# A change to a kernel

A Trainium2 kernel in raw Bass. Each change is traced through the code before it is run; then its result is given, and at the end why.

## The inputs

From the reference program:

~~~python
kernel_name = 'mk_early_fusion_d2_tok_img768_r4_3024fa'
~~~

The reference program's inputs, by name, type and shape:

~~~text
x: float32 [16, 3, 128, 128]
txt: float32 [16, 32, 192]
L0_tok_ln_weight: float32 [3840]
L0_tok_ln_bias: float32 [3840]
L0_tok_proj_weight: float32 [192, 3840]
L0_tok_proj_bias: float32 [192]
L0_attn_W_reduce: float32 [192, 96]
L0_attn_b_reduce: float32 [96]
L0_attn_W_qkv: float32 [96, 288]
L0_attn_b_qkv: float32 [288]
L0_attn_W_proj: float32 [96, 192]
L0_attn_b_proj: float32 [192]
L0_ffn_w_router: float32 [192, 8]
L0_ffn_wi: float32 [8, 192, 768]
L0_ffn_wo: float32 [8, 768, 192]
L1_attn_w_qkv: float32 [576, 192]
L1_attn_w_proj: float32 [192, 192]
L1_attn_b_proj: float32 [192]
L1_ffn_slot_params: float32 [192, 8, 4]
L1_ffn_scale: float32 []
L1_ffn_W_down: float32 [8, 192, 24]
L1_ffn_b_down: float32 [8, 24]
L1_ffn_W_up: float32 [8, 24, 192]
L1_ffn_b_up: float32 [8, 192]
~~~

## The kernel

This version passes the check below. Parts that the changes do not touch are left out, as marked.

~~~python
from contextlib import ExitStack
import concourse.bass as bass
from concourse import mybir
ALU = mybir.AluOpType
ACT = mybir.ActivationFunctionType
F32 = mybir.dt.float32
AX_X = mybir.AxisListType.X
B, C, IMG, PATCH = 16, 3, 128, 16
SIDE = IMG // PATCH
IMG_TOK = SIDE * SIDE
TXT_TOK = 32
N = IMG_TOK + TXT_TOK
D = 192
HD = D // 2
PAIRS = B // 2
# ... lines 16 to 28 left out
E, F = 8, 768
# ... lines 30 to 33 left out
SLOTS = PAIRS * CAP
NS, PS_, HS = 8, 4, 24
NP = NS * PS_
LN_EPS = 1e-5
# ... lines 38 to 40 left out
CONSTS = [("ident", 128), ("ones", 128), ("tri", 96), ("l1mask", 96), ("iota", CAP), ("vmask", 32),
          ("upmask", 2 * NS), ("rev", E), ("mult", KT), ("headmask", GRP)]
# ... lines 43 to 47 left out
def build(nc, xin, xhalo, txt, wtok, wtok2, lnw, lnb, tokbias, consts, wred, bred, wqkv0, bqkv0, wproj0, bproj0,
          wrouter, wi, wo, wq1, wkv1, wproj1, bproj1, slots, lscale, wdown, bdown, wup, bup, out):
    with ExitStack() as ctx:
        def sb(name, shape, dt=F32):
            return ctx.enter_context(nc.sbuf_tensor("sb_" + name, shape, dt))
        sems = {}
        def sem(name):
            if name not in sems:
                sems[name] = ctx.enter_context(nc.semaphore(name))
            return sems[name]
# ... lines 58 to 64 left out
        shared = sb("w_tok_e_out", [128, PAIRS * E // 2, D])
        w_tok = shared[:, 0:W_TILES]
        w_tok2 = sb("w_tok2", [HALO2, D])
        ln_w = sb("ln_w", [128, W_TILES + 1])
        ln_b = sb("ln_b", [128, W_TILES + 1])
        shared2 = sb("tok_xeT", [128, 2 * E * PAIRS * CAP])
        nx = 2 * KT * 128
        x_k = shared2[:, 0:nx].rearrange("k (q t n) -> k q t n", q=2, t=KT)
        x_sq = shared2[:, nx:2 * nx].rearrange("k (q t n) -> k q t n", q=2, t=KT)
        w_eff = shared2[:, 2 * nx:2 * nx + KT * (D + 1)].rearrange("k (t n) -> k t n", t=KT)
        tok_bias = sb("tok_bias", [128, D])
        bias_row = sb("bias_row", [128, D])
# ... lines 77 to 83 stand in the diff
        b_qkv0 = sb("b_qkv0", [C1, 3])
        w_proj0 = sb("w_proj0", [C1, D])
# ... lines 86 to 93 stand in the diff
        xrT = sb("xrT", [C1, 2, 2 * N])
        xr_rep = sb("xr_rep", [C1, 2, 2 * SEGS, GRP, SEG])
        qT = sb("qT", [C1, 2, 2, SEGS, PADSEG])
        k_exp = sb("k_exp", [C1, 2, GRP, 2 * N])
        smax = sb("smax", [128, 2, NGRP, 2 * GRP])
        ssum = sb("ssum", [128, 2, NGRP, 2 * GRP])
        oT = sb("oT", [C1, 2, 2 * N])
        shared4 = sb("hidT_attn", [128, 2 * FT * SLOTS])
        v_exp = shared4[0:GRP * SEG, 0:1536].rearrange("k (q p s c) -> k q p s c", q=2, p=2, s=SEGS)
        prob = shared4[:, 1536:1536 + 1152].rearrange("t (q g p k) -> t q g p k", q=2, g=NGRP, p=2)
        probT = shared4[0:GRP * SEG, 2688:2688 + 1536].rearrange("k (q p g t) -> k q p g t", q=2, p=2, g=NGRP)
        w_router = sb("w_router", [HD, 2, E])
# ... lines 106 to 117 left out
        xeT = shared2[0:HD].rearrange("k (a e g c) -> k a e g c", a=2, e=E, g=PAIRS)
# ... lines 119 to 121 left out
        e_out = shared[:].rearrange("s (g e) d -> s g e d", g=PAIRS)
# ... lines 123 to 136 left out
        slot_s = sb("slot_s", [HD, 6, 2 * PS_])
# ... lines 138 to 144 left out
        soft_st = sb("soft_rows_stat", [N, 12, 4])
# ... lines 146 to 161 left out
        def flip(dst, src):
            rows = src.shape[0]
            return nc.tensor.transpose(dst, src, ident[0:rows, 0:rows])
        block = ctx.enter_context(nc.Block())
        @block.sync
        def _(sp):
# ... lines 168 to 178 left out
            for dst, src in [(w_red[:], wred), (b_red[:], bred), (w_qkv0[:], wqkv0), (b_qkv0[:], bqkv0),
                             (w_proj0[:], wproj0), (b_proj0[:], bproj0.partition_broadcast(N)),
                             (w_router[:], wrouter)]:
                sp.dma_start(dst, src).then_inc(sem("attn0_in"), 16)
            with sp.Fori(1, PAIRS // 2) as i:
# ... lines 184 to 187 left out
            for dst, src in [(w_q1[:], wq1), (w_kv1[:], wkv1), (w_proj1[:], wproj1),
                             (b_proj1[:], bproj1.partition_broadcast(N)), (slot_raw[:], slots),
                             (l_scale[:], lscale.partition_broadcast(HD)), (w_down[:], wdown), (b_down[:], bdown),
                             (w_up[:], wup), (b_up[:], bup)]:
                sp.dma_start(dst, src).then_inc(sem("layer1_in"), 16)
            with sp.Fori(0, E // 2) as i:
                for q in range(2):
                    sp.wait_ge(sem("eo_ps"), i * 4 + 2 * q + 2)
                    sp.dma_start(wi_sl[:, q], wi[bass.ds(i * 2 + q, 1)]).then_inc(sem(f"wexp_in{q}"), 16)
                    sp.dma_start(wo_sl[:, q], wo[bass.ds(i * 2 + q, 1)]).then_inc(sem(f"wexp_in{q}"), 16)
            out_v = out.rearrange("b t d -> t b d")
            for b in range(0, B, 4):
                sp.wait_ge(sem("y_added"), b + 4)
                sp.dma_start(out_v[:, b:b + 4], h[:, b:b + 4]).then_inc(sem("stored"), 16)
# ... lines 202 to 207 stand in the diff
            gp.memset(h_all[:, 0:4], 0.0).then_inc(sem("pads_zero"), 1)
            gp.memset(h_all[:, B + 4:B + 8], 0.0).then_inc(sem("pads_zero"), 1)
# ... lines 210 to 225 stand in the diff
                    gp.wait_ge(sem("disp_ps"), i * 4 + 2 * q + 2)
                    if q == 0:
# ... lines 228 to 240 stand in the diff
            pe.sem_inc(sem("eo_ps"), 4)
            pe.sem_inc(sem("b_h"), 2)
            pe.wait_ge(sem("lnwb_in"), 32)
            for t in range(W_TILES):
                if t in W_CHUNKS:
                    pe.wait_ge(sem(f"wtok_in{W_CHUNKS.index(t)}"), 16)
                nc.tensor.matmul(PS[:, 0, 0:D], ln_b[:, t:t + 1].to_broadcast([128, 128]), w_tok[:, t],
                                 start=(t == 0), stop=False)
            pe.wait_ge(sem("wtok2_in"), 16)
            nc.tensor.matmul(PS[:, 0, 0:D], ln_b[0:HALO2, W_TILES:W_TILES + 1].to_broadcast([HALO2, 128]), w_tok2[:],
                             start=False, stop=True).then_inc(sem("bias_row_ps"), 1)
            pe.wait_ge(sem("cst_in"), 16)
# ... lines 253 to 258 left out
            with pe.Fori(0, PAIRS // 2) as i:
                for q in range(2):
# ... lines 261 to 267 left out
                    for t in range(KT):
                        rows = 128 if t < KT - 1 else HALO2
                        mm = nc.tensor.matmul(PS[:, 2 + q, 200:201], x_sq[0:rows, q, t], const("mult")[0:rows, t:t + 1],
# ... lines 271 to 292 left out
            with pe.Fori(0, B // 4) as i:
# ... lines 294 to 312 left out
                pe.wait_ge(sem("r_mv"), i * 4 + 4)
# ... lines 314 to 366 left out
            for k, p, terms in [(0, 0, [(tri, first[:, 0])]),
# ... lines 368 to 371 left out
                dst = PS[0:N, 3, (k * 2 + p) * PAIRS * E:(k * 2 + p + 1) * PAIRS * E]
                for j, (lhs, rhs) in enumerate(terms):
                    if (k, p, j) == (1, 0, 2):
                        pe.wait_ge(sem("r_choice"), 2)
                    mm = nc.tensor.matmul(dst, lhs, rhs, start=(j == 0), stop=(j == len(terms) - 1))
            mm.then_inc(sem("r_count_ps"), 1)
            with pe.Fori(0, PAIRS // 2) as i:
# ... lines 379 to 388 left out
            pe.wait_ge(sem("xeT"), 2 * PAIRS + 4)
            with pe.Fori(0, E // 2) as i:
                for q in range(2):
# ... lines 392 to 399 left out
                    for half in range(2):
                        pe.wait_ge(sem("e_out"), i * 8 + 4 * q + 2 * half + 2)
                        for gp_ in range(2):
                            for f in range(FT):
                                if half == 0 and gp_ == 0:
                                    pe.wait_ge(sem("hidT"), i * 2 * FT + q * FT + f + 3)
                                for z in range(2):
                                    g = half * 4 + gp_ * 2 + z
                                    mm = nc.tensor.matmul(PS[64 * z:64 * z + CAP, 2 + half, gp_ * D:(gp_ + 1) * D],
# ... lines 409 to 486 left out
            with pe.Fori(0, LAST) as i:
# ... lines 488 to 563 left out
                if j > 0:
                    soft_hidden(j - 1)
                soft_inputs(j)
            soft_hidden(3)
            pe.wait_ge(sem("s_hidm"), 2)
            for j in range(3):
                slot_outputs(j)
            for b in range(4):
                token_outputs(b)
            pe.wait_ge(sem("s_hidm"), 4)
            slot_outputs(3)
            for b in range(4, B):
# ... lines 576 to 614 stand in the diff
                    nc.scalar.copy(xnT[:, q].rearrange("k a t -> k (a t)"), PS[0:HD, 4 * q + 3, 0:4 * N]
                                   ).then_inc(sem("r_xnT"), 1)
                for q in range(2):
                    act.wait_ge(sem("r_logit_ps"), i * 2 + q + 1)
                    nc.scalar.copy(logits_all[:, bass.ds(i * 4 + 2 * q, 2), :],
                                   PS[0:N, 4 * q + 3, 4 * N:4 * N + 2 * E].rearrange("t (p e) -> t p e", p=2)
                                   ).then_inc(sem("r_logit"), 1)
            with act.Fori(0, B // 4) as i:
                for q in range(2):
                    act.wait_ge(sem("a_xnT_ps"), i * 2 + q + 1)
                    nc.scalar.copy(xnT[:, q].rearrange("k a t -> k (a t)"), PS[0:HD, 4 * q, 0:4 * N]).then_inc(sem("a_xnT"), 1)
                for q in range(2):
                    act.wait_ge(sem("a_xr_ps"), i * 2 + q + 1)
                    nc.scalar.activation(xrT[:, q], PS[0:C1, 4 * q + 1, 0:2 * N], ACT.Identity, bias=b_red[:]
                                         ).then_inc(sem("a_xrT"), 1)
                for q in range(2):
# ... lines 631 to 637 stand in the diff
                                         PS[0:C1, 4 * q, 0:2 * N].rearrange("c (p s t) -> c p s t", p=2, s=SEGS),
                                         ACT.Identity, bias=b_qkv0[:, 0:1]).then_inc(sem("a_qT"), 1)
                for q in range(2):
# ... lines 641 to 647 stand in the diff
                        nc.scalar.copy(probT[:, q, p].rearrange("k g t -> k (g t)"),
                                       PS[0:GRP * SEG, 4 * q + (0 if p else 3), 0:NGRP * 128]).then_inc(sem("a_probT"), 1)
                for q in range(2):
# ... lines 651 to 659 stand in the diff
                for q in range(2):
                    for dh in range(2):
                        act.wait_ge(sem("disp_ps"), i * 4 + 2 * q + dh + 5)
# ... lines 663 to 670 stand in the diff
                        act.wait_ge(sem("hid_ps"), i * 2 * FT + q * FT + f + 1)
                        if f == 0:
                            act.wait_ge(sem("eo_ps"), i * 4 + 2 * q + 2)
                        nc.scalar.activation(hidT[:, q, f], PS[:, f % 2, 0:SLOTS], ACT.Relu).then_inc(sem("hidT"), 1)
            def drain_comb(i):
                for q in range(2):
                    for p in range(2):
# ... lines 678 to 686 stand in the diff
                    nc.scalar.copy(xnT[:, q].rearrange("k a t -> k (a t)"), PS[0:HD, 4 * q + 3, 0:4 * N]
                                   ).then_inc(sem("b_xnT"), 1)
            def drain_keys(i):
                for q in range(2):
                    for p in range(2):
                        act.wait_ge(sem("b_kv"), i * 4 + 2 * q + p + 1)
                        nc.scalar.activation(abs_k[:, q, p], PS[0:N, 4 * q + p, 0:D], ACT.Abs).then_inc(sem("b_absk"), 1)
                    act.wait_ge(sem("b_q_ps"), i * 2 + q + 1)
                    nc.scalar.copy(q1T[:, q].rearrange("k a t -> k (a t)"), PS[0:HD, 4 * q + 2, 0:4 * N]).then_inc(sem("b_q1T"), 1)
            def drain_outputs(i):
                for q in range(2):
# ... lines 698 to 706 stand in the diff
                    act.wait_ge(sem("s_xt_ps"), j)
                nc.scalar.copy(dsp[:], PS[0:N, 5, 0:128]).then_inc(sem("s_dsp"), 1)
                act.wait_ge(sem("s_cmbT_ps"), j + 1)
                nc.scalar.copy(cmbT[:, j], PS[:, 6, 0:N]).then_inc(sem("s_cmbT"), 1)
            def soft_drain_inputs(j):
                act.wait_ge(sem("s_xt_ps"), j + 1)
# ... lines 713 to 738 stand in the diff
                if j > 1:
                    act.wait_ge(sem("s_dsp_ps"), j - 1)
                nc.scalar.activation(dspT[:, j % 2], PS[:, 4, 0:N], ACT.Exp, bias=d_st[:, 0:1],
                                     accum_out=d_st[:, 1:2]).then_inc(sem("s_dexp"), 1)
                act.wait_ge(sem("s_csub"), j + 1)
                nc.scalar.activation(cmb[:, j % 2], cmb[:, j % 2], ACT.Exp).then_inc(sem("s_cexp"), 1)
                if j > 0:
                    soft_drain_inputs(j - 1)
            def soft_gelu(part):
                a, b = DONE[part]
                act.wait_ge(sem("s_hid_ps"), b)
                for mh in range(2):
                    nc.scalar.activation(hidS[:, mh, a * 128:b * 128], PS[0:HD, (1, 7)[mh], a * 128:b * 128], ACT.Gelu,
                                         bias=b_down[:, mh:mh + 1]).then_inc(sem("s_gelu"), 1)
            soft_drain(3)
            soft_gelu(0)
            soft_drain_inputs(3)
# ... lines 756 to 772 stand in the diff
            for t in range(KT - 1):
                shifts = range(5 * t, 5 * t + 5) if t < KT_IN else range(5 * t, 5 * t + 1)
                for k in shifts:
                    if k > 0 and k in W_CHUNKS:
                        ve.wait_ge(sem(f"wtok_in{W_CHUNKS.index(k)}"), 16)
                    dst = w_eff[:, t, 0:D]
                    if k == shifts[0]:
                        ins = ve.tensor_scalar(dst, w_tok[:, k], ln_w[:, k:k + 1], None, ALU.mult)
                    else:
                        ve.wait_ge(sem("fold"), n)
                        ins = ve.scalar_tensor_tensor(dst, w_tok[:, k], ln_w[:, k:k + 1], dst, ALU.mult, ALU.add)
                    if k == shifts[-1]:
                        ins.then_inc(sem("w_eff"), 1)
                    else:
                        ins.then_inc(sem("fold"), 1)
                        n += 1
            ve.wait_ge(sem("wtok2_in"), 16)
            ve.tensor_scalar(w_eff[0:HALO2, KT - 1, 0:D], w_tok2[:], ln_w[0:HALO2, W_TILES:W_TILES + 1], None,
                             ALU.mult).then_inc(sem("w_eff"), 1)
            ve.wait_ge(sem("bias_row_ps"), 1)
            ve.wait_ge(sem("tokbias_in"), 16)
            ve.tensor_tensor(bias_row[:], PS[:, 0, 0:D], tok_bias[:], ALU.add).then_inc(sem("bias_row"), 1)
            ve.wait_ge(sem("col_sum_ps"), 1)
            ve.tensor_copy(col_sum[:], PS[:, 1, 0:D]).then_inc(sem("bias_row"), 1)
# ... lines 797 to 803 stand in the diff
                    ve.tensor_scalar(st[:, 0:1], ps[:, D:D + 1], -1.0 / PATCH_DIM, None, ALU.mult).then_inc(sem("tok_m"), 1)
                    ve.tensor_scalar(st[:, 1:2], ps[:, 200:201], 1.0 / PATCH_DIM, None, ALU.mult).then_inc(sem("tok_m"), 1)
                    ve.wait_ge(sem("tok_m"), i * 6 + q * 3 + 2)
                    ve.tensor_tensor(st[:, 2:3], st[:, 0:1], st[:, 0:1], ALU.mult).then_inc(sem("tok_m"), 1)
                    ve.wait_ge(sem("tok_m"), i * 6 + q * 3 + 3)
# ... lines 809 to 816 stand in the diff
                        ve.scalar_tensor_tensor(h[0:IMG_TOK, bass.ds(i * 4 + 2 * q + p, 1), :].rearrange("t b d -> t (b d)"),
                                                tok_mid[rows], st[rows, 9:10], bias_row[rows], ALU.mult, ALU.add
                                                ).then_inc(sem("h_tok"), 1)
            def moments(i, np_, name, base, per, at=4):
                stand(ve)
                for p in range(np_):
                    ve.bn_stats(stat6[:, p], h_all[:, bass.ds(i * np_ + (at + p), 1), :].rearrange("t b d -> t (b d)")
                                ).then_inc(sem("stat6"), 1)
                for p in range(np_):
                    ve.wait_ge(sem("stat6"), i * per + (base + p + 1))
                    stand(ve)
                    ve.bn_aggr(mv[:, p], stat6[:, p]).then_inc(sem(name + "_mv"), 1)
            def normalize(i, np_, name, dst, scale, at=4):
# ... lines 830 to 846 stand in the diff
            hm = const("headmask", C1).unsqueeze(2).to_broadcast([C1, GRP, 2 * N])
# ... lines 848 to 861 stand in the diff
                route_moments(i)
                for q in range(2):
                    ve.wait_ge(sem("a_qk_ps"), i * 2 + q + 1)
                    ve.scalar_tensor_tensor(k_exp[:, q], PS[0:C1, 4 * q, 2 * N:4 * N].unsqueeze(1).to_broadcast([C1, GRP, 2 * N]),
                                            b_qkv0[:, 1:2], hm, ALU.add, ALU.mult).then_inc(sem("a_kexp"), 1)
                route_norm(i)
                for q in range(2):
                    for p in range(2):
                        ve.wait_ge(sem("a_v_ps"), i * 4 + 2 * q + p + 1)
                        ve.tensor_tensor(v_exp[:, q, p].rearrange("k s (g c) -> k (s g) c", g=NGRP),
                                         PS[0:GRP * SEG, 4 * q + 2 + p, 0:SEGS * C1].rearrange("k (a c) -> k a c", c=32),
                                         vm.unsqueeze(1).to_broadcast([GRP * SEG, SEGS * NGRP, 32]), ALU.mult
# ... lines 874 to 883 left out
                for q in range(2):
                    pr = prob[:, q].rearrange("q g p (h k) -> q g (p h) k", k=SEG)
                    ve.wait_ge(sem("a_exp"), i * 2 + q + 1)
                    ve.tensor_reduce(ssum[:, q], pr, AX_X, ALU.add).then_inc(sem("a_sum"), 1)
# ... lines 888 to 890 left out
                    ve.tensor_tensor(pr, pr, ssum[:, q].unsqueeze(3).to_broadcast(every_key), ALU.mult
                                     ).then_inc(sem("a_prob"), 1)
                ve.wait_ge(sem("a_xnT_ps"), i * 2 + 2)
                norm_rest(i + 1)
                for q in range(2):
                    ve.wait_ge(sem("a_proj_ps"), i * 2 + q + 1)
                    ve.wait_ge(sem("h_biased"), i * 4 + 4)
                    hp = h[:, bass.ds(i * 4 + 2 * q, 2), :]
                    ve.tensor_tensor(hp, hp, PS[0:N, 4 * q + 2, 0:2 * D].rearrange("t (p d) -> t p d", p=2), ALU.add
                                     ).then_inc(sem("a_h"), 1)
                ve.wait_ge(sem("r_kept"), i + 1)
                ve.wait_ge(sem("r_xnT_ps"), i * 2 + 2)
# ... lines 903 to 909 stand in the diff
            def then(ins):
                step[0] += 1
                ins.then_inc(sem("r_step"), 1)
                ve.wait_ge(sem("r_step"), step[0])
            rev = const("rev", N).unsqueeze(1).to_broadcast([N, B, E])
            ve.wait_ge(sem("r_logit"), PAIRS + 2)
            then(ve.tensor_reduce(r_top[:, 0], logits[:], AX_X, ALU.max))
            ve.tensor_tensor(r_e[:, 0], logits[:], wide(r_top[:, 0]), ALU.subtract).then_inc(sem("r_shift"), 1)
            def pick(src, best, tmp, dst):
                then(ve.tensor_tensor(tmp, src, wide(best), ALU.is_equal))
                then(ve.tensor_tensor(tmp, tmp, rev, ALU.mult))
                then(ve.tensor_reduce(r_top[:, 1], tmp, AX_X, ALU.max))
                return ve.tensor_tensor(dst, tmp, wide(r_top[:, 1]), ALU.is_equal)
            pick(logits[:], r_top[:, 0], r_e[:, 5], r_e[:, 2]).then_inc(sem("r_first"), 1)
            ve.wait_ge(sem("r_first"), 1)
            then(ve.scalar_tensor_tensor(r_e[:, 3], r_e[:, 2], -3e38, logits[:], ALU.mult, ALU.add))
# ... lines 926 to 929 left out
            then(ve.tensor_reduce(r_top[:, 3], r_e[:, 1], AX_X, ALU.add))
            then(ve.reciprocal(r_top[:, 4], r_top[:, 3]))
            then(ve.tensor_tensor(r_e[:, 0], r_e[:, 1], wide(r_top[:, 4]), ALU.mult))
            then(ve.tensor_tensor(r_e[:, 5], r_e[:, 2], r_e[:, 4], ALU.add))
            then(ve.tensor_tensor(gate_of[:], r_e[:, 0], r_e[:, 5], ALU.mult))
            ve.wait_ge(sem("r_count_ps"), 1)
            count = PS[0:N, 3, 0:4 * PAIRS * E].rearrange("t (k p g e) -> t k g p e", k=2, p=2, g=PAIRS)
            four = lambda x: x.rearrange("t (g p) e -> t g p e", p=2)
            then(ve.tensor_tensor(four(r_e[:, 0]), four(r_e[:, 2]), count[:, 0], ALU.mult))
            then(ve.tensor_tensor(four(r_e[:, 1]), four(r_e[:, 4]), count[:, 1], ALU.mult))
            then(ve.scalar_tensor_tensor(slot_of[:], r_e[:, 0], -1.0, r_e[:, 1], ALU.add, ALU.add))
            iota = const("iota", N).unsqueeze(1).to_broadcast([N, E, CAP])
            def place(b):
                return slot_of[:, bass.ds(b, 1), :].rearrange("t b e -> t (b e)").unsqueeze(2).to_broadcast([N, E, CAP])
            with ve.Fori(0, PAIRS // 2) as i:
                for q in range(2):
                    ve.wait_ge(sem("disp_ps"), i * 4 + 2 * q + 2)
                    for p in range(2):
                        ve.tensor_tensor(onehot[:, q, p].rearrange("t (e c) -> t e c", e=E), iota,
                                         place(i * 4 + (2 * q + p)), ALU.is_equal).then_inc(sem("onehot"), 1)
            ve.wait_ge(sem("layer1_in"), 16 * 10)
            ve.tensor_tensor(slot_sq[:], slot_raw[:], slot_raw[:], ALU.mult).then_inc(sem("slot_step"), 1)
            ve.wait_ge(sem("slot_step"), 1)
            ve.tensor_reduce(slot_s[:, 3].rearrange("k (a s) -> k a s", a=2),
# ... lines 954 to 961 stand in the diff
            ve.wait_ge(sem("slot_step"), 4)
            ve.reciprocal(slot_s[:, 2], slot_s[:, 1]).then_inc(sem("slot_step"), 1)
            ve.wait_ge(sem("slot_step"), 5)
            ve.tensor_scalar(slot_s[:, 5], slot_s[:, 2], l_scale[:], None, ALU.mult).then_inc(sem("slot_step"), 1)
            ve.wait_ge(sem("slot_step"), 6)
            for a in range(2):
                ve.tensor_tensor(slot_n[:, a].rearrange("k (n s) -> k n s", n=NS),
                                 slot_raw[:, a].rearrange("k (n s) -> k n s", n=NS),
                                 slot_s[:, 5, a * PS_:(a + 1) * PS_].unsqueeze(1).to_broadcast([HD, NS, PS_]), ALU.mult
                                 ).then_inc(sem("slot_n"), 1)
            ve.wait_ge(sem("pads_zero"), 5)
            def build_comb(i):
                for q in range(2):
                    for p in range(2):
# ... lines 976 to 980 left out
                        ve.tensor_tensor(cm, cm, g, ALU.mult).then_inc(sem("comb"), 1)
            build_comb(0)
            ve.wait_ge(sem("pads_zero"), 4)
            with ve.Fori(0, E // 2) as i:
                for q in range(2):
                    for half in range(2):
                        ve.wait_ge(sem("eo_ps"), i * 4 + 2 * q + half + 5)
                        for z in range(2):
                            ve.tensor_copy(
                                e_out[64 * q:64 * q + CAP, half * 4 + z:half * 4 + z + 3:2, bass.ds(i, 1)].rearrange("s g e d -> s g (e d)"),
                                PS[64 * z:64 * z + CAP, 2 + half, 0:2 * D].rearrange("s (g d) -> s g d", g=2)
                            ).then_inc(sem("e_out"), 1)
            ve.wait_ge(sem("layer1_in"), 16 * 10)
            l1m = const("l1mask", HD)
            ve.wait_ge(sem("pads_zero"), 5)
            def add_combined(i):
                for q in range(2):
                    ve.wait_ge(sem("moe_ps"), i * 2 + q + 1)
                    hp = h[:, bass.ds(i * 4 + 2 * q, 2), :]
                    ve.tensor_tensor(hp, hp, PS[0:N, 4 * q + 2, 0:2 * D].rearrange("t (p d) -> t p d", p=2), ALU.add
# ... lines 1001 to 1008 stand in the diff
                    for p in range(2):
                        ve.wait_ge(sem("b_kv_ps"), i * 4 + 2 * q + p + 1)
                        ve.tensor_copy(kv1[:, q, p], PS[0:N, 4 * q + p, 0:2 * D]).then_inc(sem("b_kv"), 1)
                for q in range(2):
                    dn = den[:, q]
                    c = i * 12 + 6 * q
                    ve.wait_ge(sem("b_q1T"), i * 2 + q + 1)
                    for mh in range(2):
                        ve.tensor_reduce(dn[:, 0].rearrange("k (p a) -> k a p", a=2)[:, mh],
                                         q1T[:, q, mh].rearrange("k (p t) -> k p t", p=2), AX_X, ALU.add,
                                         apply_absolute_value=True).then_inc(sem("b_den"), 1)
# ... lines 1020 to 1027 left out
                    ve.tensor_tensor(dn[:, 5], dn[:, 3], dn[:, 4], ALU.mult).then_inc(sem("b_den"), 1)
                    ve.wait_ge(sem("b_den"), c + 6)
                    for p in range(2):
                        for mh in range(2):
                            j = p * 2 + mh
                            ve.scalar_tensor_tensor(kv_bd[:, q, p, mh], PS[0:HD, 4 * q + 3, j * HD:(j + 1) * HD],
                                                    dn[:, 5, j:j + 1], l1m, ALU.mult, ALU.mult).then_inc(sem("b_kvbd"), 1)
            def add_projected(i):
                for q in range(2):
                    ve.wait_ge(sem("b_proj_ps"), i * 2 + q + 1)
                    ve.wait_ge(sem("h_biased"), i * 4 + (B + 4))
                    hp = h[:, bass.ds(i * 4 + 2 * q, 2), :]
                    ve.tensor_tensor(hp, hp, PS[0:N, 4 * q + 1, 0:2 * D].rearrange("t (p d) -> t p d", p=2), ALU.add
                                     ).then_inc(sem("b_h"), 1)
            def soft_rows(j):
                ve.wait_ge(sem("b_h"), 2 * j + 4)
                moments(j, 4, "s", 3 * B + 8, 4)
                ve.wait_ge(sem("s_mv"), j * 4 + 4)
# ... lines 1046 to 1054 stand in the diff
                tick(ve.tensor_tensor(soft_st[:, 6], mv[:, :, 1], soft_st[:, 3], ALU.mult), 1)
                tick(ve.scalar_tensor_tensor(soft_st[:, 7], soft_st[:, 6], float(D) ** 0.5, soft_st[:, 2], ALU.mult, ALU.mult), 2)
                tick(ve.tensor_scalar(soft_st[:, 8], soft_st[:, 7], L2_EPS, None, ALU.add), 3)
                tick(ve.reciprocal(soft_st[:, 9], soft_st[:, 8]), 4)
                tick(ve.tensor_tensor(soft_st[:, 10], soft_st[:, 9], soft_st[:, 2], ALU.mult), 5)
                normalize(j, 4, "s_xs", xs[:, j], soft_st[:, 10])
            def soft_weights(j):
                log = PS[0:N, 0, 0:4 * NP].rearrange("t (p n) -> t p n", p=4)
                ve.wait_ge(sem("s_log_ps"), j + 1)
                ve.tensor_reduce(c_st[:, 0], log, AX_X, ALU.max).then_inc(sem("s_soft"), 1)
                ve.wait_ge(sem("s_soft"), j * 4 + 1)
                if j > 1:
                    ve.wait_ge(sem("s_cmbT_ps"), j - 1)
                ve.tensor_tensor(cmb[:, j % 2], log, c_st[:, 0].unsqueeze(2).to_broadcast([N, 4, NP]), ALU.subtract
                                 ).then_inc(sem("s_csub"), 1)
                ve.wait_ge(sem("s_logT_ps"), j + 1)
                ve.tensor_reduce(d_st[:, 0:1], PS[:, 4, 0:N], AX_X, ALU.max, negate=True).then_inc(sem("s_dmax"), 1)
                ve.wait_ge(sem("s_dexp"), j + 1)
                ve.reciprocal(d_st[:, 2:3], d_st[:, 1:2]).then_inc(sem("s_soft"), 1)
                ve.wait_ge(sem("s_soft"), j * 4 + 2)
                ve.tensor_scalar(dspT[:, j % 2], dspT[:, j % 2], d_st[:, 2:3], None, ALU.mult).then_inc(sem("s_dspT"), 1)
                ve.wait_ge(sem("s_cexp"), j + 1)
                ve.tensor_reduce(c_st[:, 1], cmb[:, j % 2], AX_X, ALU.add).then_inc(sem("s_soft"), 1)
                ve.wait_ge(sem("s_soft"), j * 4 + 3)
                ve.reciprocal(c_st[:, 2], c_st[:, 1]).then_inc(sem("s_soft"), 1)
                ve.wait_ge(sem("s_soft"), j * 4 + 4)
# ... lines 1081 to 1087 stand in the diff
                build_comb(i + 1)
                linear_middle(i)
                add_combined(i + 1)
                add_projected(i)
            soft_rows(0)
            linear_middle(LAST)
            soft_rows(1)
            add_projected(LAST)
            for j in range(4):
                soft_weights(j)
                if j < 2:
                    soft_rows(j + 2)
            upm = const("upmask", HD)
            def keep_own(part):
                a, b = DONE[part]
                for mh in range(2):
# ... lines 1104 to 1106 left out
                    ve.tensor_tensor(hv, hv, own, ALU.mult).then_inc(sem("s_hidm"), 1)
            def add_up_bias(j):
                ve.wait_ge(sem("s_yt_ps"), j + 1)
                ve.tensor_tensor(y_t[:, j], PS[:, 2 + j % 2, 0:D], b_up[:], ALU.add).then_inc(sem("s_yt"), 1)
            def add_soft(b):
                ve.wait_ge(sem("s_y_ps"), b + 1)
                ve.tensor_tensor(h[:, b], h[:, b], PS[0:N, Y_BANK[b % 4], 0:D], ALU.add).then_inc(sem("y_added"), 1)
# ... lines 1114 to 1122 left out
def constants():
# ... lines 1124 to 1140 left out
    c["mult"] = m.T
    c["headmask"] = ((r[:C1, None] % 32) // HDIM0 == r[None, :GRP])
    out = np.zeros((128, CONST_W), np.float32)
    for name, (a, w) in CONST_AT.items():
        out[:c[name].shape[0], a:a + w] = c[name]
# ... lines 1146 to 1149 left out
def kernel(**inputs):
# ... lines 1151 to 1162 left out
    xin = allk[:(KT - 1) * 128].reshape(KT - 1, 128, PAIRS, 128).transpose(2, 1, 0, 3)
    xhalo = allk[(KT - 1) * 128:].reshape(HALO2, PAIRS, 128).transpose(1, 0, 2)
    def fold(t):
        t = t.reshape(-1, P, P, 5, C).transpose(3, 4, 1, 2, 0)
        win = np.zeros((5, C, P + 2, P + 2, t.shape[-1]), np.float32)
# ... lines 1168 to 1202 left out
    for name, a in arrays.items():
        a = np.ascontiguousarray(a)
        feeds[f"in_{name}"] = a
        args[name] = nc.dram_tensor(f"in_{name}", a.shape, F32, kind="ExternalInput").ap()
# ... lines 1207 to 1210 left out
~~~

## The check

Each version is built for the chip and then run in the instruction-level simulator with its race detector on. The run must end, and the outputs must be finite and agree with the reference within bounds. A version can fail by a data race, a semaphore race, a deadlock, NaN or inf, wrong values, a read of memory that it has not written, or a refusal by the build. The simulator fills memory that was never written with NaN and refuses most reads of bytes that still belong to an earlier tile. The race detector takes semaphore waits and drains, with what follows from them, as order. Queue order serves between TensorE's matmuls and transposes, except in the row-tile case below; on another engine it does not order a compute instruction's write after an earlier compute instruction's read, whatever the distance. It also counts as data races, when nothing orders them, two engines on one PSUM bank and 32-partition quadrant, reads included; two matmuls from different row tiles of one tiling mode into one bank and quadrant; and two Pool instructions in which different Q7 cores both read or both write the same 16 partitions, the cores being counted from each operand's start partition. A wait on an engine's compute instruction covers its earlier compute instructions. Most reads of SBUF or PSUM bytes last written under another tensor's name are refused, padding included.

## Change 1, to the kernel above

~~~diff
--- before.py
+++ after.py
@@ -77,7 +77,6 @@
         col_sum = sb("col_sum", [128, D])
         tok_stat = sb("tok_stat", [128, 16])
         tok_mid = sb("tok_mid", [128, D])
-        eps_col = sb("eps_col", [128, 2])
         w_red = sb("w_red", [HD, 2, C1])
         b_red = sb("b_red", [C1, 1])
         w_qkv0 = sb("w_qkv0", [C1, 3 * C1])
@@ -86,8 +85,8 @@
         b_proj0 = sb("b_proj0", [N, D])
         stat6 = sb("stat6", [N, 4, 6])
         mv = sb("mv", [N, 4, 2])
-        rs_tmp = sb("rs_tmp", [128, 8, 4])
         rs = sb("rs", [128, 4])
+        rs_half = sb("rs_half", [128, 2, 8])
         xn = sb("xn", [N, 4, D])
         xnr = sb("xnr", [N, 4, D])
         xnT = sb("xnT", [HD, 2, 2, 2 * N])
@@ -202,6 +201,15 @@
             sp.wait_ge(sem("stored"), 16 * (B // 4))
         @block.gpsimd
         def _(gp):
+            def rsqrt(dst, var, eps, ready, count, done):
+                gp.wait_ge(sem(ready), count)
+                gp.scalar_tensor_tensor(dst, var, eps, (rs_half[0:dst.shape[0], 0, 0:dst.shape[1]] if len(dst.shape) == 2 else rs_half[0:dst.shape[0], :, 0:4]), ALU.add, ALU.pow).then_inc(sem(done), 1)
+            gp.memset(rs_half[:], -0.5).then_inc(sem("eps_ready"), 1)
+            gp.wait_ge(sem("eps_ready"), 1)
+            st = tok_stat
+            def token_rsqrt(i):
+                for q in range(2):
+                    rsqrt(st[:, 9:10], st[:, 3:4], LN_EPS, "tok_var", i * 2 + q + 1, "tok_rs")
             gp.wait_ge(sem("cst_in"), 16)
             gp.tensor_copy(w_eff[:, :, D], const("mult")).then_inc(sem("mult_ready"), 1)
             gp.memset(qT[:], 0.0).then_inc(sem("pads_zero"), 1)
@@ -210,16 +218,23 @@
             gp.wait_ge(sem("w_eff"), KT)
             gp.wait_ge(sem("bias_row_ps"), 1)
             gp.memset(shared[:], 0.0).then_inc(sem("pads_zero"), 1)
+            with gp.Fori(0, PAIRS // 2 - 1) as i:
+                token_rsqrt(i)
+            rsqrt(rs[0:N], mv[:, :, 1], LN_EPS, "a_mv", 4, "a_rs")
+            token_rsqrt(PAIRS // 2 - 1)
             gp.wait_ge(sem("attn0_in"), 16 * 7)
             def keep_normalized(i):
                 gp.wait_ge(sem("r_xn"), i * 4 + 4)
                 gp.tensor_copy(xn2_all[:, bass.ds(i * 4, 4), :], xnr[:]).then_inc(sem("r_kept"), 1)
             with gp.Fori(0, B // 4) as i:
+                rsqrt(rs[0:N], mv[:, :, 1], LN_EPS, "r_mv", i * 4 + 4, "r_rs")
                 gp.wait_ge(sem("a_xn"), i * 4 + 4)
                 for p in range(4):
                     hp = h_all[:, bass.ds(i * 4 + (4 + p), 1), :]
                     gp.tensor_tensor(hp, hp, b_proj0[:].unsqueeze(1), ALU.add).then_inc(sem("h_biased"), 1)
                 keep_normalized(i)
+                rsqrt(rs[0:N], mv[:, :, 1], LN_EPS, "a_mv", i * 4 + 8, "a_rs")
+            rsqrt(rs[0:N], mv[:, :, 1], LN_EPS, "r_mv", B + 4, "r_rs")
             keep_normalized(B // 4)
             with gp.Fori(0, PAIRS // 2) as i:
                 for q in range(2):
@@ -228,13 +243,17 @@
                         gp.wait_ge(sem("r_kept"), B // 4 + 1)
                     gp.tensor_copy(x_disp[:, q], xn2[:, bass.ds(i * 4 + 2 * q, 2), :]).then_inc(sem("xdisp"), 1)
             gp.wait_ge(sem("layer1_in"), 16 * 10)
+            rsqrt(slot_s[:, 4], slot_s[:, 0], 0.0, "slot_ss", 1, "slot_rs")
             gp.wait_ge(sem("xeT"), 2 * PAIRS + 4)
             gp.memset(shared3[:], 0.0).then_inc(sem("pads_zero"), 1)
             with gp.Fori(0, B // 4) as i:
+                rsqrt(rs[0:N], mv[:, :, 1], LN_EPS, "b_mv", i * 4 + 4, "b_rs")
                 gp.wait_ge(sem("b_xn"), i * 4 + 4)
                 for p in range(4):
                     hp = h[:, bass.ds(i * 4 + p, 1), :]
                     gp.tensor_tensor(hp, hp, b_proj1[:].unsqueeze(1), ALU.add).then_inc(sem("h_biased"), 1)
+            for j in range(4):
+                rsqrt(soft_st[:, 2:4], soft_st[:, 0:2], 0.0, "s_var", 2 * j + 2, "s_rs")
         @block.tensor
         def _(pe):
             pe.sem_inc(sem("disp_ps"), 4)
@@ -576,39 +595,18 @@
                 token_outputs(b)
         @block.scalar
         def _(act):
-            def rsqrt_seed(var, tmp, dst, eps, done):
-                nc.scalar.activation(tmp, var, ACT.Ln, bias=eps).then_inc(sem("act_ln"), 1)
-                act.wait_ge(sem("act_ln"), done)
-                return nc.scalar.activation(dst, tmp, ACT.Exp, scale=-0.5)
             act.sem_inc(sem("xeT"), 4)
             act.sem_inc(sem("hidT"), 2)
-            eps = eps_col[:, 0:1]
             act.preload_act_table_set("natural_log_exp_and_others")
-            act.wait_ge(sem("eps_ready"), 2)
-            def square_and_seed(i, ahead):
+            def square(i):
                 for q in range(2):
                     act.wait_ge(sem(f"x_in{q}"), i * 32 + 32)
                     nc.scalar.activation(x_sq[:, q, 0:KT - 1], x_k[:, q, 0:KT - 1], ACT.Square)
                     nc.scalar.activation(x_sq[0:HALO2, q, KT - 1], x_k[0:HALO2, q, KT - 1], ACT.Square).then_inc(sem("x_sq"), 1)
-                    act.wait_ge(sem("tok_var"), i * 2 + q + 1)
-                    rsqrt_seed(tok_stat[:, 3:4], tok_stat[:, 4:5], tok_stat[:, 5:6], eps,
-                               i * 2 + (q + 1 + ahead)).then_inc(sem("tok_seed"), 1)
-            with act.Fori(0, PAIRS // 2 - 1) as i:
-                square_and_seed(i, 0)
-            act.wait_ge(sem("a_mv"), 4)
-            rsqrt_seed(mv[:, :, 1], rs_tmp[0:N, 0], rs_tmp[0:N, 1], eps[0:N], PAIRS - 1).then_inc(sem("a_seed"), 1)
-            square_and_seed(PAIRS // 2 - 1, 1)
-            LN0 = PAIRS
+            with act.Fori(0, PAIRS // 2) as i:
+                square(i)
             act.wait_ge(sem("attn0_in"), 16 * 7)
             act.wait_ge(sem("pads_zero"), 4)
-            def norm_seed(i):
-                act.wait_ge(sem("a_mv"), i * 4 + 4)
-                rsqrt_seed(mv[:, :, 1], rs_tmp[0:N, 0], rs_tmp[0:N, 1], eps[0:N],
-                           i * 2 + LN0 + 1).then_inc(sem("a_seed"), 1)
-            def route_seed(i):
-                act.wait_ge(sem("r_mv"), i * 4 + 4)
-                rsqrt_seed(mv[:, :, 1], rs_tmp[0:N, 0], rs_tmp[0:N, 1], eps[0:N],
-                           i * 2 + LN0 + 2).then_inc(sem("r_seed"), 1)
             def route_drain(i):
                 for q in range(2):
                     act.wait_ge(sem("r_xnT_ps"), i * 2 + q + 1)
@@ -631,7 +629,6 @@
                     nc.scalar.activation(xr_rep[:, q], PS[0:C1, 4 * q + 1, 0:2 * N].rearrange("c (a t) -> c a t", t=SEG)
                                          .unsqueeze(2).to_broadcast([C1, 2 * SEGS, GRP, SEG]), ACT.Identity, bias=b_red[:]
                                          ).then_inc(sem("a_xrT"), 1)
-                route_seed(i)
                 for q in range(2):
                     act.wait_ge(sem("a_kexp"), i * 2 + q + 1)
                     nc.scalar.activation(qT[:, q, :, :, 0:SEG],
@@ -641,7 +638,6 @@
                     act.wait_ge(sem("a_sub"), i * 2 + q + 1)
                     nc.scalar.activation(prob[:, q], prob[:, q], ACT.Exp, scale=SCALE0).then_inc(sem("a_exp"), 1)
                 route_drain(i)
-                norm_seed(i + 1)
                 for q in range(2):
                     for p in range(2):
                         act.wait_ge(sem("a_probT_ps"), i * 4 + 2 * q + p + 1)
@@ -651,9 +647,7 @@
                     act.wait_ge(sem("a_oT_ps"), i * 2 + q + 1)
                     nc.scalar.activation(oT[:, q], PS[0:C1, 4 * q + 1, 0:2 * N], ACT.Identity, bias=b_qkv0[:, 2:3]
                                          ).then_inc(sem("a_oT"), 1)
-            route_seed(B // 4)
             route_drain(B // 4)
-            LN1 = LN0 + 2 * (B // 4) + 3
             act.wait_ge(sem("r_shift"), 1)
             nc.scalar.activation(r_e[:, 1], r_e[:, 0], ACT.Exp).then_inc(sem("r_exp"), 1)
             with act.Fori(0, PAIRS // 2) as i:
@@ -663,8 +657,6 @@
                         nc.scalar.copy(xeT[:, dh, :, bass.ds(i * 2 + q, 1)].rearrange("k e g c -> k e (g c)"),
                                        PS[0:HD, 4 + 2 * q + dh, 0:E * CAP].rearrange("k (e c) -> k e c", e=E)
                                        ).then_inc(sem("xeT"), 1)
-            act.wait_ge(sem("slot_ss"), 1)
-            rsqrt_seed(slot_s[:, 0], slot_s[:, 1], slot_s[:, 2], 0.0, LN1).then_inc(sem("slot_seed"), 1)
             with act.Fori(0, E // 2) as i:
                 for q in range(2):
                     for f in range(FT):
@@ -678,9 +670,6 @@
                         act.wait_ge(sem("combT_ps"), i * 4 + 2 * q + p + 1)
                         nc.scalar.copy(combT[:, q, p].rearrange("s e t -> s (e t)"), PS[:, 4 * q + p, 0:E // 2 * N]
                                        ).then_inc(sem("combT"), 1)
-            def linear_seed(i):
-                act.wait_ge(sem("b_mv"), i * 4 + 4)
-                rsqrt_seed(mv[:, :, 1], rs_tmp[0:N, 0], rs_tmp[0:N, 1], eps[0:N], i + LN1 + 1).then_inc(sem("b_seed"), 1)
             def drain_inputs(i):
                 for q in range(2):
                     act.wait_ge(sem("b_xnT_ps"), i * 2 + q + 1)
@@ -698,9 +687,6 @@
                     act.wait_ge(sem("b_oT_ps"), i * 2 + q + 1)
                     nc.scalar.copy(o1T[:, q].rearrange("k p a t -> k (p a t)"), PS[0:HD, 4 * q, 0:4 * N]
                                    ).then_inc(sem("b_o1T"), 1)
-            def soft_seed(j):
-                act.wait_ge(sem("s_var"), 2 * j + 2)
-                rsqrt_seed(soft_st[:, 0:2], soft_st[:, 2:4], soft_st[:, 4:6], 0.0, LN2 + j + 1).then_inc(sem("s_seed"), 1)
             def soft_drain(j):
                 act.wait_ge(sem("s_dsp_ps"), j + 1)
                 if j > 0:
@@ -713,26 +699,19 @@
                 nc.scalar.copy(x_tT[:, :, j * 128:(j + 1) * 128], PS[0:HD, 5, 128:384].rearrange("k (a s) -> k a s", a=2)
                                ).then_inc(sem("s_xtT"), 1)
             LAST = B // 4 - 1
-            LN2 = LN1 + B // 4
             drain_comb(0)
-            linear_seed(0)
             with act.Fori(0, LAST) as i:
                 drain_inputs(i)
                 drain_keys(i)
                 drain_comb(i + 1)
                 drain_outputs(i)
-                linear_seed(i + 1)
             drain_inputs(LAST)
-            soft_seed(0)
             drain_keys(LAST)
             drain_outputs(LAST)
-            soft_seed(1)
             for j in range(4):
                 act.wait_ge(sem("s_xsT_ps"), j + 1)
                 for kh in range(2):
                     nc.scalar.copy(xsT[:, kh], PS[0:HD, 2 + kh, 0:4 * N]).then_inc(sem("s_xsT"), 1)
-                if 0 < j < 3:
-                    soft_seed(j + 1)
                 if j > 0:
                     soft_drain(j - 1)
                 act.wait_ge(sem("s_dmax"), j + 1)
@@ -756,17 +735,7 @@
             soft_gelu(1)
         @block.vector
         def _(ve):
-            def refine(var, eps, seed, t, dst, base, per, i, k):
-                def tick(ins, j):
-                    ins.then_inc(sem("dve_newton"), 1)
-                    ve.wait_ge(sem("dve_newton"), i * (4 * per) + (base + 4 * k + j))
-                tick(ve.scalar_tensor_tensor(t[0], var, eps, seed, ALU.add, ALU.mult), 1)
-                tick(ve.tensor_tensor(t[1], t[0], seed, ALU.mult), 2)
-                tick(ve.tensor_scalar(t[2], t[1], -0.5, 1.5, ALU.mult, ALU.add), 3)
-                tick(ve.tensor_tensor(dst, t[2], seed, ALU.mult), 4)
             ve.sem_inc(sem("e_out"), 4)
-            ve.memset(eps_col[:, 0:1], LN_EPS).then_inc(sem("eps_ready"), 1)
-            ve.memset(eps_col[:, 1:2], 0.0).then_inc(sem("eps_ready"), 1)
             ve.wait_ge(sem("lnwb_in"), 32)
             ve.wait_ge(sem("wtok_in0"), 16)
             n = 0
@@ -797,7 +766,7 @@
             ve.wait_ge(sem("bias_row"), 2)
             ve.sem_inc(sem("tok_mid"), 2)
             st = tok_stat
-            def tokens(i, done):
+            def tokens(i):
                 for q in range(2):
                     ps = PS[:, 2 + q]
                     ve.wait_ge(sem("tok_ps"), i * 2 + q + 1)
@@ -809,8 +778,7 @@
                     ve.tensor_tensor(st[:, 3:4], st[:, 1:2], st[:, 2:3], ALU.subtract).then_inc(sem("tok_var"), 1)
                     ve.scalar_tensor_tensor(tok_mid[:], col_sum[:], st[:, 0:1], ps[:, 0:D], ALU.mult, ALU.add
                                             ).then_inc(sem("tok_mid"), 1)
-                    ve.wait_ge(sem("tok_seed"), i * 2 + q + 1)
-                    refine(st[:, 3:4], LN_EPS, st[:, 5:6], [st[:, 6:7], st[:, 7:8], st[:, 8:9]], st[:, 9:10], done, 2, i, q)
+                    ve.wait_ge(sem("tok_rs"), i * 2 + q + 1)
                     ve.wait_ge(sem("tok_mid"), i * 2 + q + 3)
                     for p in range(2):
                         rows = slice(p * IMG_TOK, (p + 1) * IMG_TOK)
@@ -830,17 +798,14 @@
                 for p in range(np_):
                     ve.tensor_scalar(dst[:, p], h_all[:, bass.ds(i * np_ + (at + p), 1), :].rearrange("t b d -> t (b d)"),
                                      mv[:, p, 0:1], scale[0:N, p:p + 1], ALU.subtract, ALU.mult).then_inc(sem(name), 1)
-            tmp4 = [rs_tmp[0:N, 2], rs_tmp[0:N, 3], rs_tmp[0:N, 4]]
             with ve.Fori(0, PAIRS // 2 - 1) as i:
-                tokens(i, 0)
+                tokens(i)
             ve.wait_ge(sem("txt_in"), 16)
             ve.wait_ge(sem("h_tok"), 4)
             moments(0, 4, "a", 0, 8)
-            ve.wait_ge(sem("a_seed"), 1)
-            refine(mv[:, :, 1], LN_EPS, rs_tmp[0:N, 1], tmp4, rs[0:N], 4 * (PAIRS - 2), 0, 0, 0)
+            ve.wait_ge(sem("a_rs"), 1)
             normalize(0, 4, "a_xn", xn, rs)
-            tokens(PAIRS // 2 - 1, 4)
-            NW0 = 4 * PAIRS
+            tokens(PAIRS // 2 - 1)
             ve.wait_ge(sem("cst_in"), 16)
             ve.wait_ge(sem("h_tok"), B)
             ve.wait_ge(sem("attn0_in"), 16 * 7)
@@ -848,14 +813,12 @@
             vm = const("vmask", GRP * SEG)
             every_key = [128, NGRP, 2 * GRP, SEG]
             def norm_rest(i):
-                ve.wait_ge(sem("a_seed"), i + 1)
-                refine(mv[:, :, 1], LN_EPS, rs_tmp[0:N, 1], tmp4, rs[0:N], NW0, 2, i, 0)
+                ve.wait_ge(sem("a_rs"), i + 1)
                 normalize(i, 4, "a_xn", xn, rs)
             def route_moments(i):
                 moments(i, 4, "r", 4, 8, at=0)
             def route_norm(i):
-                ve.wait_ge(sem("r_seed"), i + 1)
-                refine(mv[:, :, 1], LN_EPS, rs_tmp[0:N, 1], tmp4, rs[0:N], NW0, 2, i, 1)
+                ve.wait_ge(sem("r_rs"), i + 1)
                 normalize(i, 4, "r_xn", xnr, rs, at=0)
             ve.wait_ge(sem("pads_zero"), 4)
             with ve.Fori(0, B // 4) as i:
@@ -903,7 +866,6 @@
                 ve.wait_ge(sem("a_h"), i * 2 + 2)
             route_moments(B // 4)
             route_norm(B // 4)
-            NW1 = NW0 + 8 * (B // 4) + 12
             def wide(x):
                 return x.unsqueeze(2).to_broadcast([N, B, E])
             step = [0]
@@ -954,8 +916,7 @@
                              slot_sq[:].rearrange("k a (n s) -> k a s n", n=NS), AX_X, ALU.add).then_inc(sem("slot_step"), 1)
             ve.wait_ge(sem("slot_step"), 2)
             ve.tensor_scalar(slot_s[:, 0], slot_s[:, 3], TINY, None, ALU.max).then_inc(sem("slot_ss"), 1)
-            ve.wait_ge(sem("slot_seed"), 1)
-            refine(slot_s[:, 0], 0.0, slot_s[:, 2], [slot_s[:, 4], slot_s[:, 5], slot_s[:, 1]], slot_s[:, 4], NW1 - 4, 0, 0, 0)
+            ve.wait_ge(sem("slot_rs"), 1)
             ve.tensor_tensor(slot_s[:, 5], slot_s[:, 3], slot_s[:, 4], ALU.mult).then_inc(sem("slot_step"), 1)
             ve.wait_ge(sem("slot_step"), 3)
             ve.tensor_scalar(slot_s[:, 1], slot_s[:, 5], L2_EPS, None, ALU.add).then_inc(sem("slot_step"), 1)
@@ -1001,8 +962,7 @@
                                      ).then_inc(sem("moe_h"), 1)
                 ve.wait_ge(sem("moe_h"), i * 2 + 2)
                 moments(i, 4, "b", 2 * B + 8, 4)
-                ve.wait_ge(sem("b_seed"), i + 1)
-                refine(mv[:, :, 1], LN_EPS, rs_tmp[0:N, 1], tmp4, rs[0:N], NW1, 1, i, 0)
+                ve.wait_ge(sem("b_rs"), i + 1)
                 normalize(i, 4, "b_xn", xn, rs)
             def linear_middle(i):
                 for q in range(2):
@@ -1046,9 +1006,7 @@
                 ve.tensor_scalar(soft_st[:, 0], mv[:, :, 1], LN_EPS, None, ALU.add).then_inc(sem("s_var"), 1)
                 ve.tensor_scalar(soft_st[:, 1], mv[:, :, 1], TINY, None, ALU.max).then_inc(sem("s_var"), 1)
                 ve.wait_ge(sem("s_var"), 2 * j + 2)
-                ve.wait_ge(sem("s_seed"), j + 1)
-                refine(soft_st[:, 0:2], 0.0, soft_st[:, 4:6],
-                       [soft_st[:, 6:8], soft_st[:, 8:10], soft_st[:, 10:12]], soft_st[:, 2:4], NW2, 1, j, 0)
+                ve.wait_ge(sem("s_rs"), j + 1)
                 def tick(ins, k):
                     ins.then_inc(sem("s_scale"), 1)
                     ve.wait_ge(sem("s_scale"), j * 5 + k)
@@ -1081,7 +1039,6 @@
                 ve.tensor_tensor(cmb[:, j % 2], cmb[:, j % 2], c_st[:, 2].unsqueeze(2).to_broadcast([N, 4, NP]), ALU.mult
                                  ).then_inc(sem("s_cmb"), 1)
             LAST = B // 4 - 1
-            NW2 = NW1 + 4 * (B // 4)
             add_combined(0)
             with ve.Fori(0, LAST) as i:
                 ve.wait_ge(sem("combT_ps"), i * 4 + 4)
~~~

### Trace

1. Hunks in order.
 - Buffers: `eps_col` and `rs_tmp` go; `rs_half` [128,2,8] arrives.
 - Pool: gains `rsqrt`, a memset of `rs_half` to -0.5 with `eps_ready`, and calls that write `st[:,9:10]`, `rs[0:N]`, `slot_s[:,4]` and `soft_st[:,2:4]`. New semaphores are `tok_rs`, `a_rs`, `r_rs`, `slot_rs`, `b_rs`, `s_rs`.
 - ScalarE: loses every seed (Ln, Exp) and the waits on `eps_ready`, `tok_var`, `a_mv`, `r_mv`, `slot_ss`, `b_mv`, `s_var`.
 - VectorE: loses `refine` and `dve_newton`, and waits on the new semaphores.

2. Shapes and formula. The call is (var + eps) pow half. `st[:,9:10]` is [128,1] and takes `rs_half[0:128,0,0:1]`. `rs[0:N]` and `mv[:,:,1]` are [96,4] and take [96,4]. `slot_s[:,4]` is [96,8] and takes [96,8]. `soft_st[:,2:4]` is [96,2,4], and takes `rs_half[0:96,:,0:4]`, the same shape. The exponent -0.5 gives the reciprocal root. All operands lie in SBUF, so the no-PSUM rule for Pool is kept. The Trainium skill does not say whether Pool accepts the pow operator with a tensor exponent. No printed line contradicts it, but that point stays open.

3. First read of `rs_half`: the memset covers all 128 x 16 elements, and `gp.wait_ge(sem("eps_ready"), 1)` follows. The Trainium skill's GPSIMD page warns that consecutive Pool instructions are not a barrier between cores. Here the wait stands between them, and every new operand starts at partition 0, so core k also keeps to its own partitions.

4. Token trips. VectorE at i=0, q=0 increments `tok_var` to 1; Pool waits for 0*2+0+1=1 and writes column 9; VectorE waits `tok_rs` 1. At i=1, q=1 both counts are 4. Pool's Fori covers i=0..2, reaching 6; then comes the `a_mv` 4 call; then i=3 gives 7 and 8. VectorE runs `tokens` for 0..2, `moments(0, 4, "a", 0, 8)`, the `a_rs` 1 wait, then `tokens(3)`. The orders match.

5. Does Pool overwrite column 9 while VectorE still reads it in the `h` writes of the previous q? Pool waits for the next `tok_var`, a later VectorE instruction, and that wait covers the earlier readers. In the other direction, VectorE rewrites column 3 only after `tok_rs`, so Pool has read it. `tok_mid` is rewritten after the `tok_m` waits, whose instructions follow the earlier `h` writes. No unordered pair remains here.

6. Can the early Pool program block? Before its token loop it waits `cst_in`, `w_eff` KT and `bias_row_ps`. The fold on VectorE and the bias matmuls on TensorE run before any `tok_rs` wait. So Pool arrives.

7. ScalarE no longer waits `tok_var` between squares. Could `x_sq[:, q]` be rewritten for i=1 while TensorE reads it for i=0? The remaining wait is `x_in{q}` at 64, met by DMAs issued in the left-out lines 184 to 187. Those DMAs overwrite `x_k[:, q]`, which TensorE also reads, so the passing kernel must hold them on that trip's TensorE work. The printed `x_sq` matmul ends in `mm =`, but the increment and the wait are left out. A wait on the trip's last matmul covers `x_sq` too; a wait on an earlier one would not. The printed lines show no race, and this remains the weakest point.

8. Attention loop. At i=0 VectorE raises `r_mv` to 4; Pool writes `rs` and sets `r_rs` to 1; `route_norm(0)` waits 1. Pool then waits `a_xn` 4, biases, waits `r_xn` 4, keeps, and waits `a_mv` 8; `norm_rest(1)` waits `a_rs` 2, which is 1 from before the loop plus 1. At i=2 the values are `r_mv` 12, `a_mv` 16, `a_rs` 4. At i=3 they are 16, 20, 5. After the loop `r_mv` 20 gives `r_rs` 5, which `route_norm(4)` wants. The `a` moments are in left-out lines, but the removed `norm_seed(i + 1)` waited the same i*4+8.

9. Is `rs` safe, being shared by `a`, `r` and `b`? Each route write waits `r_mv`, raised after the previous `a` normalize. Each `a` write follows Pool's own `r_xn` wait in `keep_normalized`, so the route normalize has finished. `mv` is rewritten only after the matching rs wait. `stat6` is rewritten after `*_rs`, which rests on `*_mv` and thus on the aggregations. Each hazard is ordered.

10. Does a ScalarE drain lose order with the seed waits? The `qT` write still waits `a_kexp`, which follows `r_mv` on VectorE. `drain_inputs` waits `b_xnT_ps`, a TensorE instruction that rests on `b_xn`. `drain_keys(LAST)` waits `b_kv`, after `soft_rows(0)`. The remaining drains keep their PSUM semaphores.

11. Slot part. VectorE raises `slot_ss` after the onehot loop. Pool reaches its call after the `x_disp` loop and `layer1_in`; that loop needs dispatch matmuls, fed by one-hots already issued and by ScalarE drains that no longer wait for the slot. Pool's later memset, which VectorE awaits as `pads_zero` 5, stands after the call. No circle forms. Columns 3 and 4 then feed column 5 as before, and `slot_step` still reaches 3 there.

12. Layer 1 and soft rows. `b_mv` 4, 8, 12, 16 meet `b_rs` 1 to 4; the fourth lies in `add_combined(3)`, before `soft_rows(0)`. `s_var` 2, 4, 6, 8 meet `s_rs` 1 to 4. `soft_st` columns 2 and 3 are read inside the `s_scale` ticks, and the next Pool write waits a later `s_var`. Column 1 is clamped to `TINY` and column 0 carries `LN_EPS`, so neither base is zero.

13. Weighing. The printed counts match on every trip and every shared buffer has a wait both ways. The riskiest new access is the earlier `x_sq` rewrite, which rests on `act.wait_ge(sem(f"x_in{q}"), i * 32 + 32)` and the unseen reload guard; next is the acceptance of pow on Pool. No certain fault is found, so a pass is the forecast.

Verdict before the run: it passes the check (chance of passing: 82 in 100).

### Result

The version was refused by the build.

~~~text
ValueError: I-180: Engine Pool is invalid for TensorScalarPtr instruction. Must be DVE. A scalar_tensor_tensor runs only on the Vector engine (DVE), and the compiler refuses the program. Use nc.vector.scalar_tensor_tensor
  line 202, in build: @block.gpsimd
  line 222, in _: token_rsqrt(i)
  line 212, in token_rsqrt: rsqrt(st[:, 9:10], st[:, 3:4], LN_EPS, "tok_var", i * 2 + q + 1, "tok_rs")
  line 206, in rsqrt: gp.scalar_tensor_tensor(dst, var, eps, (rs_half[0:dst.shape[0], 0, 0:dst.shape[1]] if len(dst.shape) == 2 else rs_half[0:dst.shape[0], :, 0:4]), ALU.add, ALU.pow).then_inc(sem(done), 1)
~~~

## Trying a fix

The build stops in `rsqrt`, line 206, reached from `token_rsqrt` at lines 212 and 222 inside the Pool block of line 202. There `gp.scalar_tensor_tensor` becomes a TensorScalarPtr instruction on Pool, and the message allows that form only on DVE. The added helper set this off, and its other callers (`a_rs`, `r_rs`, `slot_rs`, `b_rs`, `s_rs`) share the line. Step 2 questioned `pow` with a tensor exponent, not the instruction form. A repair must compute (var + eps) to the power -0.5 on Pool in a form it may run. The exponent is one constant, so `tensor_scalar` with two immediates suffices. Moving the call to `nc.vector` would undo the offload. The array `rs_half`, its memset and the `eps_ready` wait then have no printed use and go.

~~~diff
--- before.py
+++ after.py
@@ -87,5 +87,4 @@
         mv = sb("mv", [N, 4, 2])
         rs = sb("rs", [128, 4])
-        rs_half = sb("rs_half", [128, 2, 8])
         xn = sb("xn", [N, 4, D])
         xnr = sb("xnr", [N, 4, D])
@@ -204,7 +203,5 @@
             def rsqrt(dst, var, eps, ready, count, done):
                 gp.wait_ge(sem(ready), count)
-                gp.scalar_tensor_tensor(dst, var, eps, (rs_half[0:dst.shape[0], 0, 0:dst.shape[1]] if len(dst.shape) == 2 else rs_half[0:dst.shape[0], :, 0:4]), ALU.add, ALU.pow).then_inc(sem(done), 1)
-            gp.memset(rs_half[:], -0.5).then_inc(sem("eps_ready"), 1)
-            gp.wait_ge(sem("eps_ready"), 1)
+                gp.tensor_scalar(dst, var, eps, -0.5, ALU.add, ALU.pow).then_inc(sem(done), 1)
             st = tok_stat
             def token_rsqrt(i):
~~~

One single-input instruction replaces the refused form at every call, with the same destination, ready count and completion increment, so the count chains of the trace stay as they are. SBUF use falls by the removed array. The main risk is that Pool refuses `tensor_scalar` or `pow` with immediates. A second fault may also have been hidden by the refusal, above all the earlier `x_sq` rewrite, whose reload guard is left out. A pass is more likely than not. Chance of passing: 77 in 100.

The patched version was refused by the build.

~~~text
AssertionError: tensor_scalar on nc.gpsimd: op0=add and op1=pow must each be one of bypass, add, subtract, mult, max, min, is_equal, is_gt, is_ge, is_le, is_lt, the Pool engine's TENSOR_SCALAR op set (neuron-cc: NCC_IXCG966 "Instruction engine check failed (Pool)"; a bit-vector op pair is a Vector-engine-only form there, NCC_IBIR766). not_equal and the bit-vector ops run on nc.vector.tensor_scalar; divide, pow, mod and abs_max on neither engine's tensor_scalar
  line 201, in build: @block.gpsimd
  line 219, in _: token_rsqrt(i)
  line 209, in token_rsqrt: rsqrt(st[:, 9:10], st[:, 3:4], LN_EPS, "tok_var", i * 2 + q + 1, "tok_rs")
  line 205, in rsqrt: gp.tensor_scalar(dst, var, eps, -0.5, ALU.add, ALU.pow).then_inc(sem(done), 1)
~~~

### A second try, on top of the first

The first try's cause was right, but its patch fell short: `tensor_scalar` is a legal Pool form, yet `pow` is outside its op set, and the message adds that neither engine's `tensor_scalar` takes it. The stop is line 205, reached through lines 209 and 219. The `add` half is in the list. So the sum stays a Pool `tensor_scalar`, and the power becomes a two-input `tensor_tensor`, with `rs_half` restored as exponent. The power reads the sum from `dst`, so each call needs a wait between them. Per name the ordinals are i*2+q+1 for `tok_rs`; 1, then i+2 for `a_rs`; i+1, then B//4+1 = 5 for `r_rs`; i+1 for `b_rs`. The `slot_rs` and `s_rs` calls pass eps 0.0 and need no sum. Keeping both halves on Pool keeps the change's purpose.

~~~diff
--- before.py
+++ after.py
@@ -87,4 +87,5 @@
         mv = sb("mv", [N, 4, 2])
         rs = sb("rs", [128, 4])
+        rs_half = sb("rs_half", [128, 2, 8])
         xn = sb("xn", [N, 4, D])
         xnr = sb("xnr", [N, 4, D])
@@ -201,11 +202,19 @@
         @block.gpsimd
         def _(gp):
-            def rsqrt(dst, var, eps, ready, count, done):
+            def rsqrt(dst, var, eps, ready, count, done, nth=0):
                 gp.wait_ge(sem(ready), count)
-                gp.tensor_scalar(dst, var, eps, -0.5, ALU.add, ALU.pow).then_inc(sem(done), 1)
+                if eps:
+                    gp.tensor_scalar(dst, var, eps, None, ALU.add).then_inc(sem(done + "_sum"), 1)
+                    gp.wait_ge(sem(done + "_sum"), nth)
+                    var = dst
+                rows, cols = dst.shape[0], dst.shape[1]
+                half = rs_half[0:rows, 0, 0:cols] if len(dst.shape) == 2 else rs_half[0:rows, :, 0:4]
+                gp.tensor_tensor(dst, var, half, ALU.pow).then_inc(sem(done), 1)
+            gp.memset(rs_half[:], -0.5).then_inc(sem("eps_ready"), 1)
+            gp.wait_ge(sem("eps_ready"), 1)
             st = tok_stat
             def token_rsqrt(i):
                 for q in range(2):
-                    rsqrt(st[:, 9:10], st[:, 3:4], LN_EPS, "tok_var", i * 2 + q + 1, "tok_rs")
+                    rsqrt(st[:, 9:10], st[:, 3:4], LN_EPS, "tok_var", i * 2 + q + 1, "tok_rs", i * 2 + q + 1)
             gp.wait_ge(sem("cst_in"), 16)
             gp.tensor_copy(w_eff[:, :, D], const("mult")).then_inc(sem("mult_ready"), 1)
@@ -218,5 +227,5 @@
             with gp.Fori(0, PAIRS // 2 - 1) as i:
                 token_rsqrt(i)
-            rsqrt(rs[0:N], mv[:, :, 1], LN_EPS, "a_mv", 4, "a_rs")
+            rsqrt(rs[0:N], mv[:, :, 1], LN_EPS, "a_mv", 4, "a_rs", 1)
             token_rsqrt(PAIRS // 2 - 1)
             gp.wait_ge(sem("attn0_in"), 16 * 7)
@@ -225,5 +234,5 @@
                 gp.tensor_copy(xn2_all[:, bass.ds(i * 4, 4), :], xnr[:]).then_inc(sem("r_kept"), 1)
             with gp.Fori(0, B // 4) as i:
-                rsqrt(rs[0:N], mv[:, :, 1], LN_EPS, "r_mv", i * 4 + 4, "r_rs")
+                rsqrt(rs[0:N], mv[:, :, 1], LN_EPS, "r_mv", i * 4 + 4, "r_rs", i + 1)
                 gp.wait_ge(sem("a_xn"), i * 4 + 4)
                 for p in range(4):
@@ -231,6 +240,6 @@
                     gp.tensor_tensor(hp, hp, b_proj0[:].unsqueeze(1), ALU.add).then_inc(sem("h_biased"), 1)
                 keep_normalized(i)
-                rsqrt(rs[0:N], mv[:, :, 1], LN_EPS, "a_mv", i * 4 + 8, "a_rs")
-            rsqrt(rs[0:N], mv[:, :, 1], LN_EPS, "r_mv", B + 4, "r_rs")
+                rsqrt(rs[0:N], mv[:, :, 1], LN_EPS, "a_mv", i * 4 + 8, "a_rs", i + 2)
+            rsqrt(rs[0:N], mv[:, :, 1], LN_EPS, "r_mv", B + 4, "r_rs", B // 4 + 1)
             keep_normalized(B // 4)
             with gp.Fori(0, PAIRS // 2) as i:
@@ -245,5 +254,5 @@
             gp.memset(shared3[:], 0.0).then_inc(sem("pads_zero"), 1)
             with gp.Fori(0, B // 4) as i:
-                rsqrt(rs[0:N], mv[:, :, 1], LN_EPS, "b_mv", i * 4 + 4, "b_rs")
+                rsqrt(rs[0:N], mv[:, :, 1], LN_EPS, "b_mv", i * 4 + 4, "b_rs", i + 1)
                 gp.wait_ge(sem("b_xn"), i * 4 + 4)
                 for p in range(4):
~~~

The sum uses an op that the message lists, and the power leaves `tensor_scalar` altogether. Each new wait asks for the exact ordinal of its own call, and consumers still wait only for the increment on the power. Four semaphores and the restored array are added. The risks are that Pool's `tensor_tensor` also refuses `pow`, or that the earlier `x_sq` rewrite races behind a left-out reload guard. Overall a pass is more likely than not. Chance of passing: 77 in 100.

The patched version passed the check.

The run confirms that the build accepts Pool's `add` in `tensor_scalar` and `pow` in `tensor_tensor`, and that the waits are ordered and met; the patched version was not run on a chip. The patch cures the fault for the check and keeps the work on Pool, at two instructions and a wait per call with `LN_EPS`. Of the first try, "`tensor_scalar` with two immediates suffices" was false: the build refuses `pow` in that form, even with an immediate exponent. The second try counts four added semaphores; on top of the first try it also restores `eps_ready`, which makes five.

## Why change 1 failed

One engine rule decides, from the build's message: `scalar_tensor_tensor` belongs to VectorE alone. A second rule, that neither engine's `tensor_scalar` takes `pow`, stopped only the first try. Before the change the deciding rule was kept: ScalarE made the seed with Ln and Exp, and `refine` issued its fused instruction through `ve`. No semaphore count plays a part.

On a chip. The build refuses this version, so no program exists and nothing reaches a chip.

The trace in hindsight. Step 2 went wrong. It left open "whether Pool accepts the pow operator with a tensor exponent" and took the instruction that carries the operator as legal on Pool without a check. The patched version uses `ALU.pow` on Pool with a tensor exponent, so for `tensor_tensor` the open point is settled: the build accepts it. The operator did have a limit of its own, which the first try met: it is refused in `tensor_scalar`.

The printed kernel gave a hint, though no proof: its Pool lines use `memset`, `tensor_copy` and `tensor_tensor`, while every printed `scalar_tensor_tensor`, the removed `refine` included, is issued through `ve`.

Step 13 repeated the open point about `pow`, ranked the `x_sq` rewrite of step 7 above it, and forecast a pass, which was wrong. The patched version keeps the changed ScalarE squares and passed with the race detector on, so that suspicion showed no fault. The counts of steps 4, 8 and 12 recount correctly.

Two side remarks do not hold, and neither bears on the result. Step 9 says that each `a` write of `rs` follows an `r_xn` wait on Pool; the call before the attention loop follows none, and needs none, because no printed line uses `rs` before it. Step 11 says that the ScalarE drains "no longer wait for the slot"; the printed `xeT` drains already stood before the removed `slot_ss` wait.

To carry over. When a change moves a computation from VectorE or ScalarE to Pool, check the instruction itself for that engine, and then each operator within that instruction, before operands and waits: the build refuses `scalar_tensor_tensor` on Pool and `pow` in Pool's `tensor_scalar`, but accepts `pow` in its `tensor_tensor`.
